# A change to a kernel

A Trainium2 kernel in Tile for eight cores. Each change is traced through the code before it is run; then its result is given, and at the end why.

## The inputs

From the reference program:

~~~python
kernel_name = 'mk_decoder_postln_d1_seqx_r8_305cf8'
~~~

The reference program's inputs, by name, type and shape, before any split over the cores:

~~~text
x: bfloat16 [2, 512, 128]
ctx_1024: bfloat16 [2, 154, 128]
L0_attn_Wq: bfloat16 [128, 128]
L0_attn_Wk: bfloat16 [128, 128]
L0_attn_Wv: bfloat16 [128, 128]
L0_attn_Wo: bfloat16 [128, 128]
L0_attn_bo: bfloat16 [128]
L0_xattn_Wq: bfloat16 [128, 128]
L0_xattn_bq: bfloat16 [128]
L0_xattn_Wk: bfloat16 [128, 128]
L0_xattn_bk: bfloat16 [128]
L0_xattn_Wv: bfloat16 [128, 128]
L0_xattn_bv: bfloat16 [128]
L0_xattn_Wo: bfloat16 [128, 128]
L0_xattn_bo: bfloat16 [128]
L0_ffn_gate_w: bfloat16 [15, 128]
L0_ffn_fc1_w: bfloat16 [15, 256, 128]
L0_ffn_fc1_b: bfloat16 [15, 256]
L0_ffn_geglu_mult: bfloat16 [15, 128]
L0_ffn_fc2_w: bfloat16 [15, 128, 128]
L0_ffn_fc2_b: bfloat16 [15, 128]
L0_ffn_s_fc1_w: bfloat16 [512, 128]
L0_ffn_s_fc1_b: bfloat16 [512]
L0_ffn_s_geglu_mult: bfloat16 [256]
L0_ffn_s_fc2_w: bfloat16 [128, 256]
L0_ffn_s_fc2_b: bfloat16 [128]
~~~

## The kernel

This version passes the check below. Parts that the changes do not touch are left out, as marked.

~~~python
import math
import numpy as np
import ml_dtypes
from concourse import mybir, bass
from concourse.libnrt import PhysicalAddress, get_dma_mask_from_physical, logical_to_physical_core_id
AF = mybir.ActivationFunctionType
OP = mybir.AluOpType
F32 = mybir.dt.float32
BF = mybir.dt.bfloat16
AX = mybir.AxisListType
ET = mybir.EngineType
KT = [26, 58, 90, 122, 154]
GA, GB = (4, 3), (2, 1, 0)
KGW = (154, 90)
KGA, KGB = 308, 270
SW = KGA + KGB + 5 * 256
NEG = -1.0e10
NA, NB = 88, 40
ARR = dict(wk=11.0, x=11.35, wv=11.6, wq=11.95, wk2=12.4, cst=12.8, bk=12.95, ctx=13.0, bv=13.45, wo=13.5, bo=14.0, w1_0=15.0, bq=15.3, wv2=15.2, pc=15.75,
           wo2=15.65, stair=16.0, wq2=15.95, bo2=16.25, w2_0=16.6, gw=16.9, mul=17.4, w1_1=18.3, b1=18.6, w1_2=19.7, b2=20.0, w1_3=20.4, w2_1=22.2, ws2=22.7)
def input_shard_spec():
    return {"x": ("core_a", None, None), "ctx_1024": ("core_a", None, None)}
def _consts():
    bf = ml_dtypes.bfloat16
    p = np.arange(128)
    cen = np.eye(128) - 1.0 / 128
    bd = (p[:, None] // 8 == p[None, :] // 8).astype(np.float64)
    r8 = np.zeros((128, 128))
    r8[:8] = (np.arange(8)[:, None] == p[None, :] % 8)
    cst = np.concatenate([cen, bd, r8], axis=1).astype(bf)
    rs = (p[:, None] % 8 == np.arange(8)[None, :]).astype(np.float64)
    pc = np.zeros((8, 128, 168))
    stair = np.zeros((8, 8, SW))
    for pid in range(8):
        j = pid % 4
        for t in range(5):
            m = rs.copy()
            full = np.full((8, 256), NEG)
            for r in range(8):
                i = 352 + 32 * t + 4 * r + j
                if i < 358:
                    m[:, r] = 0.0
                    full[r, :KT[t]] = 0.0
                else:
                    full[r, :i - 357] = 0.0
            k = 0 if t in GA else 1
            o = KGA * k + KGW[k] * (GA, GB)[k].index(t)
            stair[pid, :, o:o + KGW[k]] = full[:, :KGW[k]]
            o = KGA + KGB + 256 * t
            stair[pid, :, o:o + 256] = full
            i = (GA + GB).index(t)
            pc[pid, :, 8 * i:8 * i + 8] = m
        for q in range(128):
            pc[pid, :, 40 + q] = 1.0 if 4 * q + j < 358 else 0.0
    return cst, pc.astype(bf), stair.astype(bf)
class Op:
    __slots__ = ("e", "alts", "fn", "dur", "preds", "succs", "prio", "ready", "start", "end", "lat", "i", "ps", "done", "bias")
class Plan:
    LAT = {"P": 0.19, "A": 0.15, "D": 0.13, "G": 0.13, "Q": 0.0, "*": 0.15}
    def __init__(self, nbanks):
        self.ops = []
        self.wr = {}
        self.rd = {}
        self.nbanks = nbanks
    def add(self, e, fn, dur, r=(), w=(), at=0.0, bias=0.0):
        o = Op()
        o.alts = [(e, fn, dur / 1000.0)] if isinstance(e, str) else [(e_, f_, d_ / 1000.0) for e_, f_, d_ in e]
        e = o.alts[0][0] if len(o.alts) == 1 else "*"
        o.e, o.fn, o.dur, o.lat, o.i = e, o.alts[0][1], min(a[2] for a in o.alts), self.LAT[e], len(self.ops)
        o.preds, o.succs, o.ready, o.done, o.bias = {}, [], at, False, bias
        o.ps = [t for t in w if isinstance(t, Lazy) and t.psum]
        def dep(q, lat):
            if q is not o:
                o.preds[q] = max(o.preds.get(q, 0.0), lat)
        for t in r:
            for q in self.wr.get(t, ()):
                dep(q, 0.0 if q.e == "P" == e else q.lat)
        for t in w:
            for q in self.wr.get(t, ()):
                dep(q, 0.0 if q.e == e != "*" else q.lat)
            for q in self.rd.get(t, ()):
                dep(q, 0.0 if q.e == e != "*" else q.lat)
        for t in r:
            self.rd.setdefault(t, []).append(o)
        for t in w:
            self.wr.setdefault(t, []).append(o)
        for t in list(r) + list(w):
            if isinstance(t, Lazy) and t.psum:
                t.users.append(o)
        self.ops.append(o)
        return o
    def after(self, o, q, lat=0.0):
        o.preds[q] = max(o.preds.get(q, 0.0), lat)
    def run(self):
# ... lines 95 to 97 left out
        for o in reversed(self.ops):
            o.prio = o.dur + max([l + s.prio for s, l in o.succs], default=0.0) + o.bias
        n = {o: len(o.preds) for o in self.ops}
        free = {e: 8.75 for e in "PADGQ"}
        cand = [o for o in self.ops if n[o] == 0]
        banks = [None] * self.nbanks
        order = []
        def bank_for(o):
            need = [t for t in o.ps if t.bank is None]
            if not need:
                return 0.0, []
            t = need[0]
            opts = []
# ... lines 111 to 157 left out
class Lazy:
    def __init__(self, make, psum=False, spare=0):
        self.make, self.psum, self.spare = make, psum, spare
        self.t, self.bank, self.users = None, None, []
    def __getitem__(self, k):
        if self.t is None:
            self.t = self.make(self)
        return self.t[k]
def kernel(tc, ins, outs):
    nc = tc.nc
    P, A, D, G, S = nc.tensor, nc.scalar, nc.vector, nc.gpsimd, nc.sync
    g = lambda n: ins["L0_" + n]
    cst_np, pc_np, stair_np = _consts()
    cst_d = nc.inline_tensor(cst_np, name="cst_d")
    pc_d = nc.inline_tensor(pc_np, name="pc_d")
    st_d = nc.inline_tensor(stair_np, name="st_d")
    out = outs[0]
    mm, tr = P.matmul, P.transpose
    pl = Plan(7)
    with tc.sbuf_pool(name="sb", bufs=1) as sb, tc.psum_pool(name="ps", bufs=1) as pp:
        def T(shape, name, dt=BF):
            return sb.tile(shape, dt, name=name)
        def PS(shape, name, dt=F32, spare=0):
            return Lazy(lambda s: pp.tile(shape, dt, name=name, tag=f"bank{s.bank}", bufs=1), True, spare)
        def pe(fn, cols, r, w, **k):
            return pl.add("P", fn, cols * 0.55, r, w, **k)
        def act(fn, n, r, w, psum=True, ptr=0, **k):
            return pl.add("A", fn, n / 1.2 + (51 if psum else 93) + 93 * ptr, r, w, **k)
        def dve(fn, n, r, w, mode=1, ptr=0, **k):
            return pl.add("D", fn, 67 + n / (0.96 * mode) + 60 * ptr, r, w, **k)
        def cpy(dst, src, n, r, w, mode=1, **k):
            return pl.add([("A", lambda: A.copy(dst(), src()), n / 1.2 + 51), ("D", lambda: D.tensor_copy(dst(), src()), 67 + n / (0.96 * mode))], None, 0, r, w, **k)
        def pool(fn, dur, r, w, **k):
            return pl.add("G", fn, dur, r, w, **k)
        col = lambda ap: ap.rearrange("(p o) -> p o", o=1)
        row = lambda ap: ap.rearrange("(o f) -> o f", o=1)
        bc = lambda ap, sh: ap.to_broadcast(sh)
        with tc.manual_schedule(engines={ET.PE, ET.Activation, ET.DVE, ET.Pool, ET.SP}):
# ... lines 196 to 216 left out
            def f():
                D.memset(v2[:, 1, :], 0.0)
                D.memset(v2[0:26, 1, 128:129], 1.0)
                D.memset(v2[:, 0, 128:129], 1.0)
                D.memset(k2[:, 154:256], 0.0)
            pl.add("D", f, 160, w=["v2", "k2"], at=10.2)
            def f():
                D.tensor_scalar(out=nid[:], in0=ident, scalar1=-1.0, scalar2=None, op0=OP.mult)
                D.tensor_copy(id32[:], ident[0:NB, 0:NB])
                D.memset(combA[:, 15:16], 1.0)
                D.memset(combB[:, 15:16], 1.0)
            pl.add("D", f, 230, w=["nid", "macomb", "mbcomb"], at=10.4)
            xT = T([128, 512], "xT")
            wv = T([128, 128], "wv"); wq = T([128, 128], "wq"); wo = T([128, 128], "wo")
            wk2 = T([128, 128], "wk2"); wv2 = T([128, 128], "wv2"); wq2 = T([128, 128], "wq2"); wo2 = T([128, 128], "wo2")
            bo = T([128, 1], "bo"); bo2 = T([128, 1], "bo2"); bq = T([128, 1], "bq"); bk = T([128, 1], "bk"); bv = T([128, 1], "bv")
            cst = T([128, 384], "cst"); pc = T([128, 168], "pc"); ctx = T([77, 2, 128], "ctx")
            w1T = T([128, 15, 256], "w1T"); ws1T = T([128, 512], "ws1T"); w2T = T([128, 15, 128], "w2T"); ws2T = T([128, 2, 128], "ws2T")
            f1 = g("ffn_fc1_w"); f2 = g("ffn_fc2_w")
            gw = T([15, 128], "gw"); mul17 = T([17, 128], "mul17"); b2 = T([16, 128], "b2")
            fl = lambda ap: ap.rearrange("p e f -> p (e f)")
            rw = lambda ap: ap.rearrange("e f d -> (e f) d")
            pid_g = G.partition_id()
            S.dma_start_transpose(out=xT[:], in_=ins["x"][0])
            A.dma_start(out=wv[:], in_=g("attn_Wv")[:, :])
            A.dma_start(out=wq[:], in_=g("attn_Wq")[:, :])
            A.preload_act_table_set("natural_log_exp_and_others")
            S.dma_start(out=cst[:], in_=cst_d[:, :])
            S.dma_start(out=ctx[:], in_=ins["ctx_1024"][0].rearrange("(p s) d -> p s d", s=2))
            A.dma_start(out=wk2[:], in_=g("xattn_Wk")[:, :])
            A.dma_start(out=wo[:], in_=g("attn_Wo")[:, :])
            A.dma_start(out=wv2[:], in_=g("xattn_Wv")[:, :])
            for t, n in ((bk, "xattn_bk"), (bv, "xattn_bv"), (bo, "attn_bo"), (bq, "xattn_bq")):
                G.dma_start(out=t[:], in_=col(g(n)))
            G.dma_start(out=pc[:], in_=pc_d[bass.ds(pid_g, 1), :, :].rearrange("a p f -> (a p) f"))
            G.dma_start(out=stair[0:8, :], in_=st_d[bass.ds(pid_g, 1), :, :].rearrange("a p f -> (a p) f"))
            S.dma_start_transpose(out=fl(w1T[:, 0:5]), in_=rw(f1[0:5]))
            S.dma_start(out=wo2[:], in_=g("xattn_Wo")[:, :])
            S.dma_start(out=wq2[:], in_=g("xattn_Wq")[:, :])
            S.dma_start_transpose(out=fl(w2T[:, 0:5]), in_=rw(f2[0:5]))
            S.dma_start_transpose(out=fl(w1T[:, 5:10]), in_=rw(f1[5:10]))
            S.dma_start_transpose(out=fl(w1T[:, 10:15]), in_=rw(f1[10:15]))
            S.dma_start_transpose(out=ws1T[:], in_=g("ffn_s_fc1_w")[:, :])
            S.dma_start_transpose(out=fl(w2T[:, 5:15]), in_=rw(f2[5:15]))
            S.dma_start_transpose(out=ws2T[:], in_=g("ffn_s_fc2_w")[:, :])
            G.dma_start(out=bo2[:], in_=col(g("xattn_bo")))
            G.dma_start(out=gw[:], in_=g("ffn_gate_w")[:, :])
            G.dma_start(out=mul17[0:15, :], in_=g("ffn_geglu_mult")[:, :])
            G.dma_start(out=mul17[15:17, :], in_=g("ffn_s_geglu_mult").rearrange("(u f) -> u f", u=2))
            G.dma_start(out=b1[0:15, :], in_=g("ffn_fc1_b")[:, :])
            G.dma_start(out=b1[15:17, :].rearrange("u (a f) -> u a f", a=2), in_=g("ffn_s_fc1_b").rearrange("(a u f) -> u a f", a=2, u=2))
            G.dma_start(out=b2[0:15, :], in_=g("ffn_fc2_b")[:, :])
            G.dma_start(out=b2[15:16, :], in_=row(g("ffn_s_fc2_b")))
            cen = cst[:, 0:128]; bd = cst[:, 128:256]; r8 = cst[:, 256:384]
            for key, t in ARR.items():
                pl.add("Q", None, 0, w=[key], at=t)
            pl.add("Q", None, 0, w=["A0"], at=12.1)
            pl.add("G", None, 0, w=["G0"], at=17.5)
            wT = T([128, 3, 128], "wT")
            for i, (nm, w) in enumerate((("wk", wk), ("wv", wv), ("wq", wq))):
                wp = PS([128, 128], f"wp{i}", BF)
                pe(lambda w=w, wp=wp: tr(wp[:], w[:], ident), 180, [nm], [wp])
                cpy(lambda i=i: wT[:, i, :], lambda wp=wp: wp[:], 128, [wp] + (["A0"] if i else []), [f"wT{i}"], mode=2)
            xo = xT[:].rearrange("d (p n) -> d n p", n=4)[:, bass.ds(pid_t % 4, 1), :].rearrange("d o p -> d (o p)")
            kp = [PS([128, 256], f"kp{i}") for i in range(2)]
            qp = PS([128, 128], "qp")
            ek = [T([128, 256], f"ek{i}", F32) for i in range(2)]
# ... lines 284 to 286 left out
                def f(i=i):
                    for n in (2 * i, 2 * i + 1):
                        mm(kp[i][:, 128 * (n % 2):128 * (n % 2) + 128], xT[:, 128 * n:128 * n + 128], wT[:, 0, :], start=False, stop=(n % 2 == 1))
# ... lines 290 to 295 left out
                def f(i=i, vp=vp):
                    for n in range(2):
                        mm(vp[:, n, :], xT[:, 128 * (2 * i + n):128 * (2 * i + n) + 128], wT[:, 1, :], start=(n == 0), stop=(n == 1))
# ... lines 299 to 306 left out
            def f():
                for n in range(4):
                    mm(kva[:], phik[n // 2][:, n % 2, :], vaug[:, n, :], start=(n == 0), stop=(n == 3))
            pe(f, 500, ["phik0", "phik1", "vaug0", "vaug1"], [kva])
            ksb = T([128, 128], "ksb"); kvb = T([128, 128], "kvb")
            dve(lambda: D.tensor_tensor(out=ksb[:], in0=bc(kva[:, 128:129], [128, 128]), in1=bd, op=OP.mult), 128, [kva, "cst"], ["ksb"])
            dve(lambda: D.tensor_tensor(out=kvb[:], in0=kva[:, 0:128], in1=bd, op=OP.mult), 128, [kva, "cst"], ["kvb"])
# ... lines 314 to 329 left out
                def f(z=z, n=n, lo=lo, hi=hi):
                    mm(z[:], cen, bc(bo[:], [128, n]), start=True, stop=False)
                    mm(z[:], cen, xo[:, lo:hi], start=False, stop=False)
# ... lines 333 to 347 left out
            def f():
                mm(kkp[:], ident, bc(bk[:], [128, 154]), start=True, stop=False)
                mm(kkp[:], wk2[:], ctxT[:], start=False, stop=True)
# ... lines 351 to 353 left out
            def f():
                mm(vp2[:, 0, :], bc(bv[:], [128, 128]), ident, start=True, stop=False)
                mm(vp2[0:26, 1, :], bc(bv[:], [128, 26]), ident, start=False, stop=False)
                mm(vp2[0:26, 1, :], ctxT[:, 128:154], wv2[:], start=False, stop=False)
                mm(vp2[:, 0, :], ctxT[:, 0:128], wv2[:], start=False, stop=True)
            pe(f, 900, ["ctxT", "wv2", "bv"], [vp2])
            cpy(lambda: v2[:, 0, 0:128], lambda: vp2[:, 0, :], 128, [vp2], ["v2"])
            cpy(lambda: v2[0:26, 1, 0:128], lambda: vp2[0:26, 1, :], 128, [vp2], ["v2"])
            vmp = PS([128, 1], "vmp")
            def f():
                mm(vmp[:], v2[:, 0, 0:128], ones[:, 0:1], start=True, stop=False)
                mm(vmp[:], v2[:, 1, 0:128], ones[:, 0:1], start=False, stop=True)
            pe(f, 80, ["v2"], [vmp])
            vm = T([128, 1], "vm", F32); VM = T([128, 128], "VM")
            dve(lambda: D.tensor_scalar(out=vm[:], in0=vmp[:], scalar1=1.0 / 154, scalar2=None, op0=OP.mult), 1, [vmp], ["vm"])
            dve(lambda: D.tensor_scalar(out=VM[:], in0=pc[:, 40:168], scalar1=vm[:], scalar2=None, op0=OP.mult), 34, ["vm", "pc"], ["VM"])
            wom = T([128, 1], "wom", F32); wo2c = T([128, 128], "wo2c")
            def f():
                D.tensor_reduce(out=wom[:], in_=wo2[:], op=OP.add, axis=AX.X)
                D.tensor_scalar(out=wom[:], in0=wom[:], scalar1=-1.0 / 128, scalar2=None, op0=OP.mult)
            dve(f, 280, ["wo2"], ["wom"])
            dve(lambda: D.tensor_scalar(out=wo2c[:], in0=wo2[:], scalar1=wom[:], scalar2=None, op0=OP.add), 34, ["wom", "wo2"], ["wo2c"])
            z2a = PS([128, NA], "z2a")
            def f():
                mm(z2a[:], cen, bc(bo2[:], [128, NA]), start=True, stop=False)
                mm(z2a[:], wo2c[:], VM[:, 0:NA], start=False, stop=False)
                mm(z2a[:], cen, x1["a"][:], start=False, stop=True)
            pe(f, 264, ["x1a", "wo2c", "VM", "bo2", "cst"], [z2a])
            sq2 = T([128, NA], "sq2"); lv2 = T([128, NA], "lv2", F32); rs2 = T([128, NA], "rs2", F32); x2a = T([128, NA], "x2a")
            va2 = PS([128, NA], "va2")
            act(lambda: A.activation(out=sq2[:], in_=z2a[:], func=AF.Square), NA, [z2a], ["sq2"])
            pe(lambda: mm(va2[:], ovr[:], sq2[:], start=True, stop=True), NA, ["sq2"], [va2])
            act(lambda: A.activation(out=lv2[:], in_=va2[:], func=AF.Ln, bias=1e-5), NA, [va2, "set6"], ["lv2"])
            act(lambda: A.activation(out=rs2[:], in_=lv2[:], func=AF.Exp, scale=-0.5), NA, ["lv2", "set6"], ["rs2"], psum=False)
            dve(lambda: D.tensor_tensor(out=x2a[:], in0=z2a[:], in1=rs2[:], op=OP.mult), NA, [z2a, "rs2"], ["x2a"])
            z1s = T([128, NB], "z1s"); q2 = T([128, NB], "q2"); bqd = T([128, 128], "bqd"); bq32 = T([128, 1], "bq32", F32)
            cpy(lambda: z1s[:], lambda: z1["b"][:], NB, [z1["b"]], ["z1s"])
            q2p = PS([128, NB], "q2p")
            pe(lambda: mm(q2p[:], wq2[:], z1s[:], start=True, stop=True), 40, ["z1s", "wq2"], [q2p])
            dve(lambda: D.tensor_tensor(out=q2[:], in0=q2p[:], in1=rs1["b"][:], op=OP.mult), NB, [q2p, "rs1b"], ["q2"])
            def f():
                D.tensor_copy(bq32[:], bq[:])
                D.tensor_scalar(out=bqd[:], in0=bd, scalar1=bq32[:], scalar2=None, op0=OP.mult)
# ... lines 397 to 402 left out
            PT = [T([128, 3, 128], f"PT{i}") for i in range(2)]
# ... lines 404 to 408 left out
            for k, gr in enumerate((GA, GB)):
# ... lines 410 to 412 left out
                dve(lambda k=k, n=n, t0=t0: D.tensor_tensor(out=qeT[k][:], in0=bc(q2[:, 8 * t0:8 * (t0 + n)].rearrange("p (t o r) -> p t o r", t=n, o=1), [128, n, 16, 8]),
                                                            in1=bc(bd.rearrange("p (o h r) -> p o h r", o=1, h=16), [128, n, 16, 8]), op=OP.mult),
                    128 * n, ["q2", "cst"], [f"qex{k}"], mode=2)
                qx = lambda t, k=k, t0=t0: qeT[k][:, t - t0].rearrange("p h r -> p (h r)")
                so = KGA * k
                def f(k=k, so=so, kw=kw, n=n):
                    mm(lgp[k][:].rearrange("p t k -> p (t k)"), r8, stair[:, so:so + n * kw], start=True, stop=False)
                    mm(lgp[k][:], bqd[:], bc(k2[:, 0:kw].rearrange("p (o k) -> p o k", o=1), [128, n, kw]), start=False, stop=False)
                pe(f, 2 * n * kw, ["stair", "cst", "k2", "bqd", "sq1b"], [lgp[k]])
                def f(k=k, gr=gr, qx=qx, kw=kw):
                    for i, t in enumerate(gr):
                        mm(lgp[k][:, i, :], qx(t), k2[:, 0:kw], start=False, stop=(t == gr[-1]))
                pe(f, n * kw, [f"qex{k}", "k2"], [lgp[k]])
                def f(k=k):
                    for i, (t, c) in enumerate(chk[k]):
                        mm(ptp[k][:, i, :], sF(t, c), r8, start=(i == 0), stop=False)
                    for i, (t, c) in enumerate(chk[k]):
                        mm(ptp[k][:, i, :], k2[:, 128 * c:128 * c + 128], bqd[:], start=False, stop=False)
                pe(f, 768, ["stair", "cst", "k2", "bqd", "sq1b"], [ptp[k]])
                def f(k=k, qx=qx):
                    for i, (t, c) in enumerate(chk[k]):
                        mm(ptp[k][:, i, :], k2[:, 128 * c:128 * c + 128], qx(t), start=False, stop=False)
                pe(f, 384, [f"qex{k}", "k2"], [ptp[k]])
                mx = T([128, n], f"mx{k}")
                dve(lambda k=k, mx=mx: D.tensor_reduce(out=mx[:], in_=lgp[k][:], op=OP.max, axis=AX.X), n * kw, [lgp[k]], [f"mx{k}"])
                def f(k=k, gr=gr, mx=mx):
                    for i, (t, c) in enumerate(chk[k]):
                        q = gr.index(t)
                        mm(ptp[k][:, i, :], bc(mx[:, q:q + 1], [128, 128]), nid[:], start=False, stop=(i == 2))
                pe(f, 384, [f"mx{k}", "nid"], [ptp[k]])
                act(lambda k=k: A.activation(out=PT[k][:], in_=ptp[k][:], func=AF.Exp, scale=sc), 384, [ptp[k], "set6"], [f"PT{k}"])
                def f(k=k):
                    if k == 0:
                        mm(avp[0][:, 0, :], PT[0][:, 0, :], v2[:, 0, :], start=True, stop=False)
                        mm(avp[0][:, 0, :], PT[0][:, 1, :], v2[:, 1, :], start=False, stop=False)
                        mm(avp[0][:, 1, :], PT[0][:, 2, :], v2[:, 0, :], start=False, stop=True)
                    else:
                        for i in range(3):
                            mm(avp[1][:, i, :], PT[1][:, i, :], v2[:, 0, :], start=(i == 0), stop=(i == 2))
# ... lines 452 to 460 left out
                def f(k=k, gr=gr):
                    for i, t in enumerate(gr):
                        mm(atp[:, 8 * t:8 * t + 8], Pm[k][:, i, :], rsl[k][:, i, :], start=(k == 0 and i == 0), stop=(k == 1 and i == 2))
                pe(f, 45 * n, [f"Pm{k}", f"rsl{k}"], [atp])
            cpy(lambda: at[:], lambda: atp[:], NB, [atp], ["at"])
            z2b = PS([NB, 128], "z2b"); z2t = PS([128, NB], "z2t")
            def f():
                mm(z2b[:], bc(bo2[:], [128, NB]), cen, start=True, stop=False)
                mm(z2b[:], x1["b"][:], cen, start=False, stop=False)
                mm(z2b[:], VM[:, NA:128], wo2c[:], start=False, stop=False)
            pe(f, 384, ["x1b", "bo2", "cst", "VM", "wo2c", "PT1"], [z2b])
            def f():
                mm(z2t[:], cen, bc(bo2[:], [128, NB]), start=True, stop=False)
                mm(z2t[:], cen, x1["b"][:], start=False, stop=False)
                mm(z2t[:], wo2c[:], VM[:, NA:128], start=False, stop=False)
            pe(f, 160, ["x1b", "bo2", "cst", "VM", "wo2c", "PT1"], [z2t])
            pe(lambda: mm(z2b[:], at[:], wo2c[:], start=False, stop=True), 128, ["at", "wo2c"], [z2b])
            pe(lambda: mm(z2t[:], wo2c[:], at[:], start=False, stop=True), 40, ["at", "wo2c"], [z2t])
            z2s = T([128, NB], "z2s"); st2 = T([NB, 6], "st2", F32); mv2 = T([NB, 2], "mv2", F32); ve2 = T([NB, 1], "ve2", F32)
            rsb = T([NB, 1], "rsb", F32); x2b = T([128, NB], "x2b")
            dve(lambda: D.bn_stats(st2[:], z2b[:]), 128, [z2b], ["st2"])
            dve(lambda: D.bn_aggr(mv2[:], st2[:]), 8, ["st2"], ["mv2"])
            dve(lambda: D.tensor_scalar(out=ve2[:], in0=mv2[:, 1:2], scalar1=1e-5, scalar2=None, op0=OP.add), 1, ["mv2"], ["ve2"])
# ... lines 484 to 487 left out
            dve(lambda: D.tensor_tensor(out=x2b[:], in0=z2s[:], in1=rbp[:], op=OP.mult), NB, ["z2s", rbp], ["x2b"])
# ... lines 489 to 497 left out
            dve(lambda: D.tensor_copy(gT[:], gtp[:, 0:15]), 15, [gtp], ["gT"])
            w2m = [T([128, n, 128], f"w2m{i}") for i, n in enumerate((5, 5, 5, 2))]
            for i in range(4):
                n = (5, 5, 5, 2)[i]
                srcw = w2T[:, 5 * i:5 * i + n] if i < 3 else ws2T[:]
                for lo, hi in ((0, 2), (2, n)) if n > 2 else ((0, 2),):
                    pool(lambda i=i, lo=lo, hi=hi, srcw=srcw: G.tensor_tensor(
                        out=w2m[i][:, lo:hi], in0=srcw[:, lo:hi], in1=bc(mulT[:, 5 * i + lo:5 * i + hi].rearrange("f (u o) -> f u o", o=1), [128, hi - lo, 128]), op=OP.mult),
                        285 * (hi - lo), [("w2_0", "w2_1", "w2_1", "ws2")[i], "mulT", "G0"], [f"w2m{i}"])
            w2 = lambda u: w2m[u // 5][:, u % 5, :]
            w2key = lambda u: f"w2m{u // 5}"
            def f():
                G.memset(everyA[:], 0.0)
                G.memset(everyB[:], 0.0)
            pl.add("G", f, 2000, r=["w2m0", "w2m1", "w2m2", "w2m3"], w=["every"])
            def gate(x2, xk, n, nm, comb, tanh, gT, gk):
                gp = PS([n, 16], nm + "gp")
                pe(lambda: mm(gp[:, 0:15], x2, gT[:], start=True, stop=True), 40, [xk, gk], [gp])
                m8 = T([n, 8], nm + "m8", F32); lc = T([n, 15], nm + "lc", F32); th = T([n, 15], nm + "th", F32)
                dn = T([n, 15], nm + "dn", F32); rr = T([n, 15], nm + "rr", F32); e = T([n, 15], nm + "e", F32)
                S_ = T([n, 1], nm + "S", F32); cu = T([n, 15], nm + "cu", F32); den = T([n, 1], nm + "den", F32); rd = T([n, 1], nm + "rd", F32)
                dve(lambda: D.max(m8[:], gp[:, 0:15]), 15, [gp], [nm + "m8"])
                dve(lambda: D.tensor_scalar(out=lc[:], in0=gp[:, 0:15], scalar1=m8[:, 0:1], scalar2=None, op0=OP.subtract), 15, [gp, nm + "m8"], [nm + "lc"], ptr=1)
                if tanh:
                    act(lambda: A.activation(out=th[:], in_=lc[:], func=AF.Tanh, scale=rsb[:]), 15, [nm + "lc", "gelu", "rsb"], [nm + "th"], psum=False)
                    dve(lambda: D.tensor_scalar(out=dn[:], in0=th[:], scalar1=-1.0, scalar2=1.0, op0=OP.mult, op1=OP.add), 15, [nm + "th"], [nm + "dn"])
                    dve(lambda: D.reciprocal(rr[:], dn[:]), 90, [nm + "dn"], [nm + "rr"])
                    dve(lambda: D.scalar_tensor_tensor(out=e[:], in0=th[:], scalar=1.0, in1=rr[:], op0=OP.add, op1=OP.mult, accum_out=S_[:]), 15, [nm + "th", nm + "rr"], [nm + "e"])
                else:
                    act(lambda: A.activation(out=e[:], in_=lc[:], func=AF.Exp, accum_out=S_[:]), 15, [nm + "lc", "set6"], [nm + "e"], psum=False, ptr=1)
                dve(lambda: D.scalar_tensor_tensor(out=cu[:], in0=gp[:, 0:15], scalar=m8[:, 2:3], in1=e[:], op0=OP.is_ge, op1=OP.mult, accum_out=den[:]), 15, [gp, nm + "m8", nm + "e"], [nm + "cu"], ptr=1)
                dve(lambda: D.scalar_tensor_tensor(out=den[:], in0=S_[:], scalar=1e-20, in1=den[:], op0=OP.mult, op1=OP.add), 1, [nm + "e", nm + "cu"], [nm + "den"])
                dve(lambda: D.reciprocal(rd[:], den[:]), 8, [nm + "den"], [nm + "rd"])
                dve(lambda: D.tensor_scalar(out=comb[:, 0:15], in0=cu[:], scalar1=rd[:], scalar2=None, op0=OP.mult), 15, [nm + "cu", nm + "rd"], [nm + "comb"], ptr=1)
                ctp2 = PS([16, n], nm + "ctp", BF)
                combT = T([16, n], nm + "cT")
                pe(lambda: tr(ctp2[:], comb[:], ident[0:n, 0:n]), 110, [nm + "comb"], [ctp2])
                cpy(lambda: combT[:], lambda: ctp2[:], n, [ctp2], [nm + "cT"], mode=2)
                return combT
            def moe(x2, xk, n, groups, nm, comb, tanh, mine, pre, poolmul):
                combT = gate(z2s[:], "z2s", n, nm, comb, True, gTh, "gT") if tanh else gate(x2, xk, n, nm, comb, False, gT, "gT")
                z3 = PS([n, 128], nm + "z3")
                def f():
                    mm(z3[:], x2, ident, start=True, stop=False)
                    mm(z3[:], combT[:], b2[:], start=False, stop=False)
                pe(f, 400, [xk, nm + "cT", "b2"], [z3])
                last = groups[-1]
                for (u0, un) in groups:
                    hp = [PS([128, un, n], f"{nm}h{a}_{u0}", spare=1) for a in range(2)]
                    keys = [sorted({w1key[(u, a)] for u in range(u0, u0 + un)}) for a in range(2)]
                    ce = max(0, min(un, 15 - u0))
                    for a in (1, 0):
                        def f(a=a, u0=u0, un=un, hp=hp):
                            mm(hp[a][:], b1[:, 128 * a:128 * a + 128], bc(ident[:, u0:u0 + un].rearrange("k (u o) -> k u o", o=1), [128, un, n]), start=True, stop=False)
                            for u in range(un):
                                mm(hp[a][:, u, :], w1(u0 + u, a), x2, start=False, stop=(u == un - 1))
                        pe(f, 2 * un * n, [xk, "b1"] + keys[a] + (["gelu"] if a == 1 else []), [hp[a]])
                    gl = T([128, un, n], f"{nm}gl{u0}"); a_ = T([128, un, n], f"{nm}a{u0}")
                    act(lambda gl=gl, hp=hp: A.activation(out=gl[:], in_=hp[1][:], func=AF.Gelu), un * n, [hp[1], "gelu"], [f"{nm}gl{u0}"])
                    ak = f"{nm}a{u0}"
                    if ce > 0:
                        cb = PS([128, ce, n], f"{nm}cb{u0}", spare=1)
                        def f(ce=ce, u0=u0, cb=cb):
                            for u in range(ce):
                                mm(cb[:, u, :], bc(comb[:, u0 + u:u0 + u + 1], [n, 128]), ident[0:n, 0:n], start=(u == 0), stop=(u == ce - 1))
                        pe(f, ce * max(n, 60), [nm + "comb"], [cb])
                        t1 = T([128, ce, n], f"{nm}t{u0}")
                        if pre:
                            cs = T([128, ce, n], f"{nm}cs{u0}")
                            cpy(lambda cs=cs: cs[:], lambda cb=cb: cb[:], ce * n, [cb], [f"{nm}cs{u0}"])
                            dve(lambda t1=t1, hp=hp, cs=cs, ce=ce: D.tensor_tensor(out=t1[:], in0=hp[0][:, 0:ce], in1=cs[:], op=OP.mult), ce * n, [hp[0], f"{nm}cs{u0}"], [f"{nm}t{u0}"])
                            if poolmul:
                                pool(lambda t1=t1, gl=gl, a_=a_, ce=ce: G.tensor_tensor(out=a_[:, 0:ce], in0=gl[:, 0:ce], in1=t1[:], op=OP.mult), ce * n * 2.2, [f"{nm}gl{u0}", f"{nm}t{u0}"], [ak])
                            else:
                                dve(lambda t1=t1, gl=gl, a_=a_, ce=ce: D.tensor_tensor(out=a_[:, 0:ce], in0=gl[:, 0:ce], in1=t1[:], op=OP.mult), ce * n, [f"{nm}gl{u0}", f"{nm}t{u0}"], [ak], mode=2)
                        else:
                            dve(lambda t1=t1, gl=gl, hp=hp, ce=ce: D.tensor_tensor(out=t1[:], in0=gl[:, 0:ce], in1=hp[0][:, 0:ce], op=OP.mult), ce * n, [hp[0], f"{nm}gl{u0}"], [f"{nm}t{u0}"])
                            dve(lambda t1=t1, cb=cb, a_=a_, ce=ce: D.tensor_tensor(out=a_[:, 0:ce], in0=t1[:], in1=cb[:], op=OP.mult), ce * n, [cb, f"{nm}t{u0}"], [ak])
                    if ce < un:
                        dve(lambda gl=gl, hp=hp, a_=a_, ce=ce, un=un: D.tensor_tensor(out=a_[:, ce:un], in0=gl[:, ce:un], in1=hp[0][:, ce:un], op=OP.mult), (un - ce) * n, [hp[0], f"{nm}gl{u0}"], [ak])
                    def f(a_=a_, u0=u0, un=un):
                        for u in range(un):
                            mm(z3[:], a_[:, u, :], w2(u0 + u), start=False, stop=(u0 + u == 16))
                    pe(f, 128 * un, [ak] + sorted({w2key(u) for u in range(u0, u0 + un)}), [z3])
                st6 = T([n, 6], nm + "st6", F32); mv = T([n, 2], nm + "mv", F32); r3 = T([n, 1], nm + "r3", F32)
                dve(lambda: D.bn_stats(st6[:], z3[:]), 128, [z3], [nm + "st"])
                dve(lambda: D.bn_aggr(mv[:], st6[:]), 8, [nm + "st"], [nm + "mv"])
                if tanh:
                    l3 = T([n, 1], nm + "l3", F32)
                    act(lambda: A.activation(out=l3[:], in_=mv[:, 1:2], func=AF.Ln, bias=1e-5), 1, [nm + "mv", "set6b"], [nm + "l3"], psum=False)
                    act(lambda: A.activation(out=r3[:], in_=l3[:], func=AF.Exp, scale=-0.5), 1, [nm + "l3", "set6b"], [nm + "r3"], psum=False)
                else:
                    def f():
                        G.tensor_scalar(out=r3[:], in0=mv[:, 1:2], scalar1=1e-5, scalar2=None, op0=OP.add)
                        G.tensor_tensor(out=r3[:], in0=r3[:], in1=mhalf[0:n, :], op=OP.pow)
                    pool(f, 780, [nm + "mv"], [nm + "r3"])
                return dve(lambda: D.tensor_scalar(out=mine[:], in0=z3[:], scalar1=mv[:, 0:1], scalar2=r3[:], op0=OP.subtract, op1=OP.mult), 128, [z3, nm + "mv", nm + "r3"], [nm + "mine"], ptr=2)
            mineA = T([NA, 128], "mineA"); mineB = T([NB, 128], "mineB")
            gelu_ld = pl.add("A", lambda: A.preload_act_table_set("gelu_and_others"), 1283, [], ["gelu"])
            moe(x2a[:], "x2a", NA, [(0, 5), (5, 5), (10, 5), (15, 2)], "ma", combA, False, mineA, True, False)
            n6 = len(pl.ops)
            moe(x2b[:], "x2b", NB, [(0, 8), (8, 9)], "mb", combB, True, mineB, False, False)
            for o in pl.rd.get("set6", []):
                pl.after(gelu_ld, o)
            back = pl.add("A", lambda: A.preload_act_table_set("natural_log_exp_and_others"), 1283, [], [])
            for o in pl.rd.get("gelu", []):
                if o.e == "A":
                    pl.after(back, o)
            for o in pl.rd.get("set6b", []):
                pl.after(o, back)
            order = topo(pl.ops)
            pl.ops = order
            sched = pl.run()
            warm = pp.tile([128, 256], F32, name="warm", tag="warm", bufs=1)
            tprev = 10.4
            for o in sched:
                if o.fn is None:
                    continue
                if o.e == "P":
                    gap = (o.start - tprev) * 1000
                    rate = 0.83 if o.start < 14.0 else 0.53
                    c = int(gap * 0.8 / rate) // 64 * 64 if o.start < 36.0 else 0
                    while c >= 64:
                        k = min(c, 256)
# ... lines 622 to 642 left out
        S.dma_start(out=ov[0:NA], in_=everyA[:].rearrange("p (b n) d -> p b n d", b=2))
        S.dma_start(out=ov[NA:128], in_=everyB[:].rearrange("p (b n) d -> p b n d", b=2))
# ... lines 645 to 650 left out
    out, st = [], [o for o in ops if n[o] == 0]
# ... lines 652 to 661 left out
~~~

## The check

Each version is built for the chip and then run in the instruction-level simulator with its race detector on. The run must end, and the outputs must be finite and agree with the reference within bounds. A version can fail by a data race, a semaphore race, a deadlock, NaN or inf, wrong values, a read of memory that it has not written, or a refusal by the build. The simulator fills memory that was never written with NaN and refuses most reads of bytes that still belong to an earlier tile. Tile gives a tile its slot at its first write; tiles of one tag take their slots in the order in which the code first writes them, while other ready work may be reordered; a deadlock over slots is found when the kernel is built. The race detector takes semaphore waits and drains, with what follows from them, as order. Queue order serves between TensorE's matmuls and transposes, except in the row-tile case below; on another engine it does not order a compute instruction's write after an earlier compute instruction's read, whatever the distance. It also counts as data races, when nothing orders them, two engines on one PSUM bank and 32-partition quadrant, reads included; two matmuls from different row tiles of one tiling mode into one bank and quadrant; and two Pool instructions in which different Q7 cores both read or both write the same 16 partitions, the cores being counted from each operand's start partition. A wait on an engine's compute instruction covers its earlier compute instructions. Most reads of SBUF or PSUM bytes last written under another tensor's name are refused, padding included.

## Change 1, to the kernel above

~~~diff
--- before.py
+++ after.py
@@ -16,8 +16,8 @@
 SW = KGA + KGB + 5 * 256
 NEG = -1.0e10
 NA, NB = 88, 40
-ARR = dict(wk=11.0, x=11.35, wv=11.6, wq=11.95, wk2=12.4, cst=12.8, bk=12.95, ctx=13.0, bv=13.45, wo=13.5, bo=14.0, w1_0=15.0, bq=15.3, wv2=15.2, pc=15.75,
-           wo2=15.65, stair=16.0, wq2=15.95, bo2=16.25, w2_0=16.6, gw=16.9, mul=17.4, w1_1=18.3, b1=18.6, w1_2=19.7, b2=20.0, w1_3=20.4, w2_1=22.2, ws2=22.7)
+ARR = dict(x=11.4, wk=11.4, wv=11.7, wq=12.05, cst=12.4, wk2=12.8, ctx=13.0, wo=13.5, wv2=13.9, stair=14.0, pc=14.3, wq2=14.5, wo2=15.0, bk=12.95, bv=13.45, bo=14.0, bq=14.5, bo2=15.0,
+           w1_0=15.2, w1_1=16.5, w2_0=17.6, gw=15.8, mul=16.7, w1_2=18.8, b1=17.6, b2=18.6, w2_1=20.2, w1_3=21.0, ws2=22.0)
 def input_shard_spec():
     return {"x": ("core_a", None, None), "ctx_1024": ("core_a", None, None)}
 def _consts():
@@ -29,7 +29,7 @@
     r8[:8] = (np.arange(8)[:, None] == p[None, :] % 8)
     cst = np.concatenate([cen, bd, r8], axis=1).astype(bf)
     rs = (p[:, None] % 8 == np.arange(8)[None, :]).astype(np.float64)
-    pc = np.zeros((8, 128, 168))
+    pc = np.zeros((8, 128, 80))
     stair = np.zeros((8, 8, SW))
     for pid in range(8):
         j = pid % 4
@@ -50,8 +50,8 @@
             stair[pid, :, o:o + 256] = full
             i = (GA + GB).index(t)
             pc[pid, :, 8 * i:8 * i + 8] = m
-        for q in range(128):
-            pc[pid, :, 40 + q] = 1.0 if 4 * q + j < 358 else 0.0
+        for q in range(NA, 128):
+            pc[pid, :, 40 + q - NA] = 1.0 if 4 * q + j < 358 else 0.0
     return cst, pc.astype(bf), stair.astype(bf)
 class Op:
     __slots__ = ("e", "alts", "fn", "dur", "preds", "succs", "prio", "ready", "start", "end", "lat", "i", "ps", "done", "bias")
@@ -98,7 +98,7 @@
         for o in reversed(self.ops):
             o.prio = o.dur + max([l + s.prio for s, l in o.succs], default=0.0) + o.bias
         n = {o: len(o.preds) for o in self.ops}
-        free = {e: 8.75 for e in "PADGQ"}
+        free = {"P": 10.4, "A": 8.75, "D": 8.75, "G": 8.75, "Q": 8.75}
         cand = [o for o in self.ops if n[o] == 0]
         banks = [None] * self.nbanks
         order = []
@@ -230,36 +230,33 @@
             wv = T([128, 128], "wv"); wq = T([128, 128], "wq"); wo = T([128, 128], "wo")
             wk2 = T([128, 128], "wk2"); wv2 = T([128, 128], "wv2"); wq2 = T([128, 128], "wq2"); wo2 = T([128, 128], "wo2")
             bo = T([128, 1], "bo"); bo2 = T([128, 1], "bo2"); bq = T([128, 1], "bq"); bk = T([128, 1], "bk"); bv = T([128, 1], "bv")
-            cst = T([128, 384], "cst"); pc = T([128, 168], "pc"); ctx = T([77, 2, 128], "ctx")
+            cst = T([128, 384], "cst"); pc = T([128, 80], "pc"); ctx = T([77, 2, 128], "ctx")
             w1T = T([128, 15, 256], "w1T"); ws1T = T([128, 512], "ws1T"); w2T = T([128, 15, 128], "w2T"); ws2T = T([128, 2, 128], "ws2T")
             f1 = g("ffn_fc1_w"); f2 = g("ffn_fc2_w")
             gw = T([15, 128], "gw"); mul17 = T([17, 128], "mul17"); b2 = T([16, 128], "b2")
             fl = lambda ap: ap.rearrange("p e f -> p (e f)")
             rw = lambda ap: ap.rearrange("e f d -> (e f) d")
-            pid_g = G.partition_id()
             S.dma_start_transpose(out=xT[:], in_=ins["x"][0])
-            A.dma_start(out=wv[:], in_=g("attn_Wv")[:, :])
-            A.dma_start(out=wq[:], in_=g("attn_Wq")[:, :])
+            for t, n in ((wv, "attn_Wv"), (wq, "attn_Wq")):
+                A.dma_start(out=t[:], in_=g(n)[:, :])
             A.preload_act_table_set("natural_log_exp_and_others")
-            S.dma_start(out=cst[:], in_=cst_d[:, :])
-            S.dma_start(out=ctx[:], in_=ins["ctx_1024"][0].rearrange("(p s) d -> p s d", s=2))
+            A.dma_start(out=cst[:], in_=cst_d[:, :])
             A.dma_start(out=wk2[:], in_=g("xattn_Wk")[:, :])
-            A.dma_start(out=wo[:], in_=g("attn_Wo")[:, :])
-            A.dma_start(out=wv2[:], in_=g("xattn_Wv")[:, :])
-            for t, n in ((bk, "xattn_bk"), (bv, "xattn_bv"), (bo, "attn_bo"), (bq, "xattn_bq")):
+            A.dma_start(out=ctx[:], in_=ins["ctx_1024"][0].rearrange("(p s) d -> p s d", s=2))
+            for t, n in ((wo, "attn_Wo"), (wv2, "xattn_Wv"), (wq2, "xattn_Wq"), (wo2, "xattn_Wo")):
+                A.dma_start(out=t[:], in_=g(n)[:, :])
+            pid_s = S.partition_id()
+            S.dma_start(out=stair[0:8, :], in_=st_d[bass.ds(pid_s, 1), :, :].rearrange("a p f -> (a p) f"))
+            S.dma_start(out=pc[:], in_=pc_d[bass.ds(pid_s, 1), :, :].rearrange("a p f -> (a p) f"))
+            S.dma_start_transpose(out=fl(w1T[:, 0:5]), in_=rw(f1[0:5]))
+            S.dma_start_transpose(out=fl(w1T[:, 5:10]), in_=rw(f1[5:10]))
+            S.dma_start_transpose(out=fl(w2T[:, 0:5]), in_=rw(f2[0:5]))
+            S.dma_start_transpose(out=fl(w1T[:, 10:15]), in_=rw(f1[10:15]))
+            S.dma_start_transpose(out=fl(w2T[:, 5:15]), in_=rw(f2[5:15]))
+            S.dma_start_transpose(out=ws1T[:], in_=g("ffn_s_fc1_w")[:, :])
+            S.dma_start_transpose(out=ws2T[:], in_=g("ffn_s_fc2_w")[:, :])
+            for t, n in ((bk, "xattn_bk"), (bv, "xattn_bv"), (bo, "attn_bo"), (bq, "xattn_bq"), (bo2, "xattn_bo")):
                 G.dma_start(out=t[:], in_=col(g(n)))
-            G.dma_start(out=pc[:], in_=pc_d[bass.ds(pid_g, 1), :, :].rearrange("a p f -> (a p) f"))
-            G.dma_start(out=stair[0:8, :], in_=st_d[bass.ds(pid_g, 1), :, :].rearrange("a p f -> (a p) f"))
-            S.dma_start_transpose(out=fl(w1T[:, 0:5]), in_=rw(f1[0:5]))
-            S.dma_start(out=wo2[:], in_=g("xattn_Wo")[:, :])
-            S.dma_start(out=wq2[:], in_=g("xattn_Wq")[:, :])
-            S.dma_start_transpose(out=fl(w2T[:, 0:5]), in_=rw(f2[0:5]))
-            S.dma_start_transpose(out=fl(w1T[:, 5:10]), in_=rw(f1[5:10]))
-            S.dma_start_transpose(out=fl(w1T[:, 10:15]), in_=rw(f1[10:15]))
-            S.dma_start_transpose(out=ws1T[:], in_=g("ffn_s_fc1_w")[:, :])
-            S.dma_start_transpose(out=fl(w2T[:, 5:15]), in_=rw(f2[5:15]))
-            S.dma_start_transpose(out=ws2T[:], in_=g("ffn_s_fc2_w")[:, :])
-            G.dma_start(out=bo2[:], in_=col(g("xattn_bo")))
             G.dma_start(out=gw[:], in_=g("ffn_gate_w")[:, :])
             G.dma_start(out=mul17[0:15, :], in_=g("ffn_geglu_mult")[:, :])
             G.dma_start(out=mul17[15:17, :], in_=g("ffn_s_geglu_mult").rearrange("(u f) -> u f", u=2))
@@ -270,7 +267,7 @@
             cen = cst[:, 0:128]; bd = cst[:, 128:256]; r8 = cst[:, 256:384]
             for key, t in ARR.items():
                 pl.add("Q", None, 0, w=[key], at=t)
-            pl.add("Q", None, 0, w=["A0"], at=12.1)
+            pl.add("Q", None, 0, w=["A0"], at=12.5)
             pl.add("G", None, 0, w=["G0"], at=17.5)
             wT = T([128, 3, 128], "wT")
             for i, (nm, w) in enumerate((("wk", wk), ("wv", wv), ("wq", wq))):
@@ -364,9 +361,10 @@
                 mm(vmp[:], v2[:, 0, 0:128], ones[:, 0:1], start=True, stop=False)
                 mm(vmp[:], v2[:, 1, 0:128], ones[:, 0:1], start=False, stop=True)
             pe(f, 80, ["v2"], [vmp])
-            vm = T([128, 1], "vm", F32); VM = T([128, 128], "VM")
+            vm = T([128, 1], "vm", F32); VM = T([128, NB], "VM"); vmb = T([128, 1], "vmb")
             dve(lambda: D.tensor_scalar(out=vm[:], in0=vmp[:], scalar1=1.0 / 154, scalar2=None, op0=OP.mult), 1, [vmp], ["vm"])
-            dve(lambda: D.tensor_scalar(out=VM[:], in0=pc[:, 40:168], scalar1=vm[:], scalar2=None, op0=OP.mult), 34, ["vm", "pc"], ["VM"])
+            act(lambda: A.activation(out=vmb[:], in_=vmp[:], func=AF.Copy, scale=1.0 / 154), 1, [vmp], ["vmb"])
+            dve(lambda: D.tensor_scalar(out=VM[:], in0=pc[:, 40:80], scalar1=vm[:], scalar2=None, op0=OP.mult), 34, ["vm", "pc"], ["VM"])
             wom = T([128, 1], "wom", F32); wo2c = T([128, 128], "wo2c")
             def f():
                 D.tensor_reduce(out=wom[:], in_=wo2[:], op=OP.add, axis=AX.X)
@@ -376,9 +374,14 @@
             z2a = PS([128, NA], "z2a")
             def f():
                 mm(z2a[:], cen, bc(bo2[:], [128, NA]), start=True, stop=False)
-                mm(z2a[:], wo2c[:], VM[:, 0:NA], start=False, stop=False)
-                mm(z2a[:], cen, x1["a"][:], start=False, stop=True)
-            pe(f, 264, ["x1a", "wo2c", "VM", "bo2", "cst"], [z2a])
+                mm(z2a[:], wo2c[:], bc(vmb[:], [128, NA]), start=False, stop=False)
+            pe(f, 176, ["wo2c", "vmb", "bo2", "cst", "lv1a"], [z2a])
+            pe(lambda: mm(z2a[:], cen, x1["a"][:], start=False, stop=True), 88, ["x1a", "cst"], [z2a])
+            z2as = T([128, NA], "z2as"); lvt = T([NA, 1], "lvt", F32); rst = T([NA, 1], "rst", F32); vtp = PS([NA, 1], "vtp")
+            cpy(lambda: z2as[:], lambda: z2a[:], NA, [z2a], ["z2as"])
+            pe(lambda: mm(vtp[:], sq2[:], ovr[:, 0:1], start=True, stop=True), 40, ["sq2"], [vtp])
+            act(lambda: A.activation(out=lvt[:], in_=vtp[:], func=AF.Ln, bias=1e-5), 1, [vtp, "set6"], ["lvt"])
+            act(lambda: A.activation(out=rst[:], in_=lvt[:], func=AF.Exp, scale=-0.5), 1, ["lvt", "set6"], ["rst"], psum=False)
             sq2 = T([128, NA], "sq2"); lv2 = T([128, NA], "lv2", F32); rs2 = T([128, NA], "rs2", F32); x2a = T([128, NA], "x2a")
             va2 = PS([128, NA], "va2")
             act(lambda: A.activation(out=sq2[:], in_=z2a[:], func=AF.Square), NA, [z2a], ["sq2"])
@@ -418,7 +421,7 @@
                 def f(k=k, so=so, kw=kw, n=n):
                     mm(lgp[k][:].rearrange("p t k -> p (t k)"), r8, stair[:, so:so + n * kw], start=True, stop=False)
                     mm(lgp[k][:], bqd[:], bc(k2[:, 0:kw].rearrange("p (o k) -> p o k", o=1), [128, n, kw]), start=False, stop=False)
-                pe(f, 2 * n * kw, ["stair", "cst", "k2", "bqd", "sq1b"], [lgp[k]])
+                pe(f, 2 * n * kw, ["stair", "cst", "k2", "bqd", "ksb"], [lgp[k]])
                 def f(k=k, gr=gr, qx=qx, kw=kw):
                     for i, t in enumerate(gr):
                         mm(lgp[k][:, i, :], qx(t), k2[:, 0:kw], start=False, stop=(t == gr[-1]))
@@ -428,7 +431,7 @@
                         mm(ptp[k][:, i, :], sF(t, c), r8, start=(i == 0), stop=False)
                     for i, (t, c) in enumerate(chk[k]):
                         mm(ptp[k][:, i, :], k2[:, 128 * c:128 * c + 128], bqd[:], start=False, stop=False)
-                pe(f, 768, ["stair", "cst", "k2", "bqd", "sq1b"], [ptp[k]])
+                pe(f, 768, ["stair", "cst", "k2", "bqd", "ksb"], [ptp[k]])
                 def f(k=k, qx=qx):
                     for i, (t, c) in enumerate(chk[k]):
                         mm(ptp[k][:, i, :], k2[:, 128 * c:128 * c + 128], qx(t), start=False, stop=False)
@@ -467,12 +470,12 @@
             def f():
                 mm(z2b[:], bc(bo2[:], [128, NB]), cen, start=True, stop=False)
                 mm(z2b[:], x1["b"][:], cen, start=False, stop=False)
-                mm(z2b[:], VM[:, NA:128], wo2c[:], start=False, stop=False)
+                mm(z2b[:], VM[:], wo2c[:], start=False, stop=False)
             pe(f, 384, ["x1b", "bo2", "cst", "VM", "wo2c", "PT1"], [z2b])
             def f():
                 mm(z2t[:], cen, bc(bo2[:], [128, NB]), start=True, stop=False)
                 mm(z2t[:], cen, x1["b"][:], start=False, stop=False)
-                mm(z2t[:], wo2c[:], VM[:, NA:128], start=False, stop=False)
+                mm(z2t[:], wo2c[:], VM[:], start=False, stop=False)
             pe(f, 160, ["x1b", "bo2", "cst", "VM", "wo2c", "PT1"], [z2t])
             pe(lambda: mm(z2b[:], at[:], wo2c[:], start=False, stop=True), 128, ["at", "wo2c"], [z2b])
             pe(lambda: mm(z2t[:], wo2c[:], at[:], start=False, stop=True), 40, ["at", "wo2c"], [z2t])
@@ -509,8 +512,8 @@
             def f():
                 G.memset(everyA[:], 0.0)
                 G.memset(everyB[:], 0.0)
-            pl.add("G", f, 2000, r=["w2m0", "w2m1", "w2m2", "w2m3"], w=["every"])
-            def gate(x2, xk, n, nm, comb, tanh, gT, gk):
+            pl.add("G", f, 2000, r=["w2_1", "w1_3", "ws2"], w=["every"])
+            def gate(x2, xk, n, nm, comb, tanh, gT, gk, rst, rk):
                 gp = PS([n, 16], nm + "gp")
                 pe(lambda: mm(gp[:, 0:15], x2, gT[:], start=True, stop=True), 40, [xk, gk], [gp])
                 m8 = T([n, 8], nm + "m8", F32); lc = T([n, 15], nm + "lc", F32); th = T([n, 15], nm + "th", F32)
@@ -519,12 +522,12 @@
                 dve(lambda: D.max(m8[:], gp[:, 0:15]), 15, [gp], [nm + "m8"])
                 dve(lambda: D.tensor_scalar(out=lc[:], in0=gp[:, 0:15], scalar1=m8[:, 0:1], scalar2=None, op0=OP.subtract), 15, [gp, nm + "m8"], [nm + "lc"], ptr=1)
                 if tanh:
-                    act(lambda: A.activation(out=th[:], in_=lc[:], func=AF.Tanh, scale=rsb[:]), 15, [nm + "lc", "gelu", "rsb"], [nm + "th"], psum=False)
+                    act(lambda: A.activation(out=th[:], in_=lc[:], func=AF.Tanh, scale=rst[:]), 15, [nm + "lc", "gelu", rk], [nm + "th"], psum=False)
                     dve(lambda: D.tensor_scalar(out=dn[:], in0=th[:], scalar1=-1.0, scalar2=1.0, op0=OP.mult, op1=OP.add), 15, [nm + "th"], [nm + "dn"])
                     dve(lambda: D.reciprocal(rr[:], dn[:]), 90, [nm + "dn"], [nm + "rr"])
                     dve(lambda: D.scalar_tensor_tensor(out=e[:], in0=th[:], scalar=1.0, in1=rr[:], op0=OP.add, op1=OP.mult, accum_out=S_[:]), 15, [nm + "th", nm + "rr"], [nm + "e"])
                 else:
-                    act(lambda: A.activation(out=e[:], in_=lc[:], func=AF.Exp, accum_out=S_[:]), 15, [nm + "lc", "set6"], [nm + "e"], psum=False, ptr=1)
+                    act(lambda: A.activation(out=e[:], in_=lc[:], func=AF.Exp, scale=rst[:], accum_out=S_[:]), 15, [nm + "lc", "set6", rk], [nm + "e"], psum=False, ptr=1)
                 dve(lambda: D.scalar_tensor_tensor(out=cu[:], in0=gp[:, 0:15], scalar=m8[:, 2:3], in1=e[:], op0=OP.is_ge, op1=OP.mult, accum_out=den[:]), 15, [gp, nm + "m8", nm + "e"], [nm + "cu"], ptr=1)
                 dve(lambda: D.scalar_tensor_tensor(out=den[:], in0=S_[:], scalar=1e-20, in1=den[:], op0=OP.mult, op1=OP.add), 1, [nm + "e", nm + "cu"], [nm + "den"])
                 dve(lambda: D.reciprocal(rd[:], den[:]), 8, [nm + "den"], [nm + "rd"])
@@ -535,12 +538,12 @@
                 cpy(lambda: combT[:], lambda: ctp2[:], n, [ctp2], [nm + "cT"], mode=2)
                 return combT
             def moe(x2, xk, n, groups, nm, comb, tanh, mine, pre, poolmul):
-                combT = gate(z2s[:], "z2s", n, nm, comb, True, gTh, "gT") if tanh else gate(x2, xk, n, nm, comb, False, gT, "gT")
-                z3 = PS([n, 128], nm + "z3")
+                combT = gate(z2s[:], "z2s", n, nm, comb, True, gTh, "gT", rsb, "rsb") if tanh else gate(z2as[:], "z2as", n, nm, comb, False, gT, "gT", rst, "rst")
+                z3 = PS([128, n], nm + "z3")
                 def f():
-                    mm(z3[:], x2, ident, start=True, stop=False)
-                    mm(z3[:], combT[:], b2[:], start=False, stop=False)
-                pe(f, 400, [xk, nm + "cT", "b2"], [z3])
+                    mm(z3[:], ident, x2, start=True, stop=False)
+                    mm(z3[:], b2[:], combT[:], start=False, stop=False)
+                pe(f, 2 * n + 40, [xk, nm + "cT", "b2"], [z3])
                 last = groups[-1]
                 for (u0, un) in groups:
                     hp = [PS([128, un, n], f"{nm}h{a}_{u0}", spare=1) for a in range(2)]
@@ -577,10 +580,13 @@
                         dve(lambda gl=gl, hp=hp, a_=a_, ce=ce, un=un: D.tensor_tensor(out=a_[:, ce:un], in0=gl[:, ce:un], in1=hp[0][:, ce:un], op=OP.mult), (un - ce) * n, [hp[0], f"{nm}gl{u0}"], [ak])
                     def f(a_=a_, u0=u0, un=un):
                         for u in range(un):
-                            mm(z3[:], a_[:, u, :], w2(u0 + u), start=False, stop=(u0 + u == 16))
-                    pe(f, 128 * un, [ak] + sorted({w2key(u) for u in range(u0, u0 + un)}), [z3])
+                            mm(z3[:], w2(u0 + u), a_[:, u, :], start=False, stop=(u0 + u == 16))
+                    pe(f, n * un + 20, [ak] + sorted({w2key(u) for u in range(u0, u0 + un)}), [z3])
                 st6 = T([n, 6], nm + "st6", F32); mv = T([n, 2], nm + "mv", F32); r3 = T([n, 1], nm + "r3", F32)
-                dve(lambda: D.bn_stats(st6[:], z3[:]), 128, [z3], [nm + "st"])
+                z3s = T([128, n], nm + "z3s"); z3p = PS([n, 128], nm + "z3p", BF)
+                cpy(lambda: z3s[:], lambda: z3[:], n, [z3], [nm + "z3s"])
+                pe(lambda: tr(z3p[:], z3s[:], ident), 128, [nm + "z3s"], [z3p])
+                dve(lambda: D.bn_stats(st6[:], z3p[:]), 128, [z3p], [nm + "st"])
                 dve(lambda: D.bn_aggr(mv[:], st6[:]), 8, [nm + "st"], [nm + "mv"])
                 if tanh:
                     l3 = T([n, 1], nm + "l3", F32)
@@ -591,7 +597,7 @@
                         G.tensor_scalar(out=r3[:], in0=mv[:, 1:2], scalar1=1e-5, scalar2=None, op0=OP.add)
                         G.tensor_tensor(out=r3[:], in0=r3[:], in1=mhalf[0:n, :], op=OP.pow)
                     pool(f, 780, [nm + "mv"], [nm + "r3"])
-                return dve(lambda: D.tensor_scalar(out=mine[:], in0=z3[:], scalar1=mv[:, 0:1], scalar2=r3[:], op0=OP.subtract, op1=OP.mult), 128, [z3, nm + "mv", nm + "r3"], [nm + "mine"], ptr=2)
+                return dve(lambda: D.tensor_scalar(out=mine[:], in0=z3p[:], scalar1=mv[:, 0:1], scalar2=r3[:], op0=OP.subtract, op1=OP.mult), 128, [z3p, nm + "mv", nm + "r3"], [nm + "mine"], ptr=2)
             mineA = T([NA, 128], "mineA"); mineB = T([NB, 128], "mineB")
             gelu_ld = pl.add("A", lambda: A.preload_act_table_set("gelu_and_others"), 1283, [], ["gelu"])
             moe(x2a[:], "x2a", NA, [(0, 5), (5, 5), (10, 5), (15, 2)], "ma", combA, False, mineA, True, False)
@@ -609,7 +615,7 @@
             pl.ops = order
             sched = pl.run()
             warm = pp.tile([128, 256], F32, name="warm", tag="warm", bufs=1)
-            tprev = 10.4
+            tprev = 10.45
             for o in sched:
                 if o.fn is None:
                     continue
~~~

### Trace

1. The diff, hunk by hunk.
 - `ARR`: modelled arrival times change; no buffer is touched.
 - `pc`: host array goes from 168 to 80 columns, and the mask covers only tokens `NA` to 127.
 - `free`: the modelled start of "P" moves to 10.4.
 - DMAs: `cst`, `ctx`, `wq2`, `wo2` move to the A queue; `stair` and `pc` move to S with `pid_s`; the G queue keeps the biases; `pid_g` goes.
 - `A0` moves to 12.5.
 - `VM` shrinks to [128, 40]; `vmb` [128, 1] bf16 is new, written by an activation from `vmp`.
 - `z2a` is split into two planned ops; new `z2as`, `lvt`, `rst` and PSUM `vtp`.
 - `lgp` and `ptp` gating key changes from "sq1b" to "ksb".
 - `z2b` and `z2t` read `VM[:]`.
 - "every" memset reads different keys.
 - `gate` takes `rst, rk`; the Exp branch gains `scale=rst[:]`.
 - `z3` becomes [128, n], with `z3s` and a transpose into `z3p`.
 - `tprev` becomes 10.45.

2. `pc` layout. Columns 0 to 39 hold five 8-wide masks. The loop writes `40 + q - NA` for q = 88, 100, 127: columns 40, 52, 79, so width 80 fits. Do tokens below 88 lose a mask they needed? The largest index is 4·87 + 3 = 351 < 358, so every value there was 1.0. The replacement `bc(vmb[:], [128, NA])` is therefore the same quantity. `VM[:, NA:128]` had 40 columns, and `VM[:]` has 40. Shapes and values agree.

3. `vmb`: `A.activation(out=vmb[:], in_=vmp[:], func=AF.Copy, scale=1.0 / 154)` reads PSUM fp32 and writes SBUF bf16. ScalarE may read PSUM. It declares read of `vmp` after the `pe(f, 80, ["v2"], [vmp])` op, so the planner finds a writer. `vm` and `vmb` are two readers of one bank on A and D; the Trainium skill (PSUM page) says two engines on one bank and quadrant collide, reads included, and that Tile's tracking serialises same-bank pairs is what covers this. The existing `z2a` already has readers on A and D in the same way, under the same tracking. No fault appears in these lines.

4. DMA moves. `stair[0:8, :]` and `pc[:]` are written on S under the same tile names, indexed with `pid_s = S.partition_id()`, taken on the issuing engine. The transposes are all issued from S, so there is still one transposing stream. Is `pid_g` read elsewhere? No printed line reads it after the change; lines 196 to 216 and 622 to 642 are left out and are not guessed at.

5. `z2a` split. First op: `start=True` with `bo2`, then `wo2c` by `vmb`. Second op: `cen` by `x1["a"]`, `stop=True`. Both are on "P" and both write `z2a`, so the second has the first as a predecessor. `z2as` copy and `sq2` activation come later in program order and read `z2a`, so they have both as predecessors. Key "lv1a" is not printed as written; if nothing wrote it, it would merely add no edge.

6. The new `vtp` op. Quoted in program order:
 `pe(lambda: mm(vtp[:], sq2[:], ovr[:, 0:1], start=True, stop=True), 40, ["sq2"], [vtp])`
 then `lvt`, `rst`, and only then
 `sq2 = T([128, NA], "sq2"); ...` and
 `act(lambda: A.activation(out=sq2[:], in_=z2a[:], func=AF.Square), NA, [z2a], ["sq2"])`.
 Does Python fail on the name? `sq2` is a local of `kernel`, and the lambda looks it up when called, from the emission loop after `pl.run()`. By then it is bound, so no name error arises.

7. Does the planner know that `vtp` needs `sq2` first? `add` runs `for t in r: for q in self.wr.get(t, ()): dep(...)`. At the moment of this call `self.wr` has no entry "sq2", since the Square activation is added three calls later; printed code has no other writer of that key (the first-layer key is "sq1b" in style). So the `vtp` op receives no predecessor for "sq2". It is then recorded: `self.rd.setdefault("sq2", []).append(o)`.

8. When the Square activation is added, `for t in w: ... for q in self.rd.get(t, ()): dep(q, ...)` finds the `vtp` op as a reader of "sq2". It becomes a predecessor of the Square activation, with latency 0.19. The edge is reversed: reader first, writer afterwards. Could `topo` or `run` put them the other way? Parts of both are left out, but `n = {o: len(o.preds)}` with `cand` of ops at zero shows that an op becomes a candidate once its predecessors are counted off; a schedule honouring `preds` has `vtp` strictly before the Square. There is no cycle, since `vtp` depends on nothing in that chain, so no planning hang results.

9. At emission. The kernel runs under `tc.manual_schedule` over the five engines, and the emission loop walks `sched`. The `mm(vtp[:], sq2[:], ...)` instruction is therefore traced before any instruction writes `sq2`. Tile derives dependencies from access history: at that point there is no earlier write of `sq2`, so no wait on the Square can be created; the later write becomes a write-after-read. Is there another tile name "sq2" written earlier? The diff's `T([128, NA], "sq2")` is the sole printed creation, with a pool of `bufs=1`. So the matmul's stationary operand, 128 by 88 bf16, is read from bytes nobody has written, before the tile even has its slot. That holds on every schedule that keeps the edges.

10. What follows downstream: `lvt = Ln(vtp + 1e-5)`, `rst = Exp(-0.5 lvt)`, used as `scale=rst[:]` in the gate's Exp. With NaN fill those would become NaN, but the unwritten read precedes them.

11. Gate. The Exp branch now uses `z2as` for `x2`, with `rst` [88, 1] as per-partition scale; "rst" and "z2as" are added before `moe` is called, so those edges run the right way. Logits scale with a positive per-token factor, so `is_ge` against `m8[:, 2:3]` keeps the same selection. The tanh branch passes `rsb`, unchanged.

12. `z3` flip. `mm(z3, ident, x2)`: [128, n]. `mm(z3, b2, combT)`: contraction 16, output [128, n]. `mm(z3, w2(u), a_[:, u, :])`: output [128, n]. First trip u = 0, middle u = 8, last u = 16 with `stop=True`; for n = 88, one output row is 352 bytes, inside a bank. `z3s` is bf16 [128, n], `tr` gives `z3p` [n, 128] bf16, matching dtype; its count 128 is even and contiguous. VectorE may read bf16 from PSUM. `z3s` is written before `z3p` is added, so the edge is right.

13. Remaining places. "ksb" is written by a `dve` op before the attention loop, so `lgp` and `ptp` still have a predecessor. "every" reads three arrival keys; the memset targets have no other printed writer before it. `free`, `tprev` and `A0` alter modelled times only.

14. Weighing. Steps 2 to 5 and 11 to 13 show no fault in the printed lines. Step 8 is certain: the `vtp` matmul is planned ahead of the only write of `sq2`. The expected first failure is a read of never-written memory; NaN in `rst` would only be its consequence.

Verdict before the run: it reads memory that it has not written, or goes out of bounds (chance of passing: 3 in 100).

### Result

The version read memory that it had not written, or went out of bounds.

~~~text
concourse.bass_interp.WorkerFailure: Worker process crashed during simulation: 1 (exit code 1), 3 (exit code 1), 4 (exit code 1), 5 (exit code 1), 6 (exit code 1), 8 (exit code 1)
Worker 1 raised RuntimeError: Attempt to read data for sbuf tensor sq2_221 (id: 78) accessed memory that's uninitialized
(The other workers' errors are in this exception's `raised`, and on stderr.)
~~~

## Trying a fix

Steps 7 to 9 found it: tensor sq2_221 in the message is the tile `sq2`, read by the `vtp` matmul that was planned before the Square activation. A repair can add the readers after that writer, so that "sq2" gives an edge; no other printed key shows this slip.

~~~diff
--- before.py
+++ after.py
@@ -380,10 +380,10 @@
             z2as = T([128, NA], "z2as"); lvt = T([NA, 1], "lvt", F32); rst = T([NA, 1], "rst", F32); vtp = PS([NA, 1], "vtp")
             cpy(lambda: z2as[:], lambda: z2a[:], NA, [z2a], ["z2as"])
+            sq2 = T([128, NA], "sq2"); lv2 = T([128, NA], "lv2", F32); rs2 = T([128, NA], "rs2", F32); x2a = T([128, NA], "x2a")
+            va2 = PS([128, NA], "va2")
+            act(lambda: A.activation(out=sq2[:], in_=z2a[:], func=AF.Square), NA, [z2a], ["sq2"])
             pe(lambda: mm(vtp[:], sq2[:], ovr[:, 0:1], start=True, stop=True), 40, ["sq2"], [vtp])
             act(lambda: A.activation(out=lvt[:], in_=vtp[:], func=AF.Ln, bias=1e-5), 1, [vtp, "set6"], ["lvt"])
             act(lambda: A.activation(out=rst[:], in_=lvt[:], func=AF.Exp, scale=-0.5), 1, ["lvt", "set6"], ["rst"], psum=False)
-            sq2 = T([128, NA], "sq2"); lv2 = T([128, NA], "lv2", F32); rs2 = T([128, NA], "rs2", F32); x2a = T([128, NA], "x2a")
-            va2 = PS([128, NA], "va2")
-            act(lambda: A.activation(out=sq2[:], in_=z2a[:], func=AF.Square), NA, [z2a], ["sq2"])
             pe(lambda: mm(va2[:], ovr[:], sq2[:], start=True, stop=True), NA, ["sq2"], [va2])
             act(lambda: A.activation(out=lv2[:], in_=va2[:], func=AF.Ln, bias=1e-5), NA, [va2, "set6"], ["lv2"])
~~~

With the Square activation added first, `self.wr` holds "sq2" when the `vtp` matmul is added, so plan and trace both put the write first, and `lvt` and `rst` follow it. No tile or bank is added, but the plan changes its order, so the 7 planned banks may be assigned differently. A second fault could have been hidden in the flipped `z3` path or in left-out lines; the printed shapes and keys there agree, so a pass is likely. Chance of passing: 85 in 100.

The patched version passed the check.

The pass confirms that the "sq2" order was the failing version's only fault under this check; the patched version was not run on a chip. The patch cures the fault: the matmul waits for the Square, whose output it reads. It gives up no part of the change, and no other printed line needs mending. The other hunks were tested together, so none is proven alone.

## Why change 1 failed

The deciding rule is in the printed `Plan.add`: `for q in self.wr.get(t, ())` finds only writers already registered, and a writer added later waits for the readers before it. Before the change, the only printed reader of "sq2", the `va2` matmul, stood below the Square.

A chip would be harmed: the matmul would use leftover SBUF bytes, so `rst`, the scale in the gate's `Exp`, would be arbitrary. This was not run.

The trace in hindsight. The forecast was right, for the right cause. Steps 7 and 8 decided it, and both hold. One step is false: step 13 says `free`, `tprev` and `A0` "alter modelled times only". `tprev` and `o.start` enter `gap` and hence `c`, the count behind the warm-up loop `while c >= 64`, so the emitted program can change too; `free` and `A0` move `o.start` and can change the planned order. Step 8 rested partly on left-out parts of `run` and `topo`; the message agrees with its reading. The doubts on `vmb`, the moved DMAs, the `z2a` split and the flipped `z3` are settled for this check by the patched version, which keeps them.

To carry over. When an operation is added to a planner that finds dependencies from the writers registered so far, check that the call adding each operand's writer stands above it, or that the edge is added by hand, as `pl.after` does for "set6b"; a late-bound lambda hides the wrong order from Python.
